# A change to a kernel

A Trainium2 kernel in raw Bass. Each change is traced through the code before it is run; then its result is given, and at the end why.

## The inputs

From the reference program:

~~~python
kernel_name = 'mk_xattn_seq_d1_seqx_r8_1af5b7'
_drawn_inputs = setup_inputs
def setup_inputs(seed: int=0):
    np.random.seed(seed)
    _w = jnp.asarray
    def _rec_inputs():
        import jax
        import jax.numpy as jnp
        _rk = jax.random.key(seed)
        x = -0.0002928 + 1 * jax.random.normal(jax.random.fold_in(_rk, 1), (16, 100, 128), jnp.float32)
        _lenS = 100 - jax.random.randint(jax.random.fold_in(_rk, 7), (16,), 0, max(1, 100 // 4) + 1, jnp.int32)
        _lenS2 = 1444 - jax.random.randint(jax.random.fold_in(_rk, 8), (16,), 0, max(1, 1444 // 4) + 1, jnp.int32)
        _ctx_1024P = jax.random.normal(jax.random.fold_in(_rk, 11), (16, 16, 128), jnp.float32)
        _ctx_1024c = jax.random.dirichlet(jax.random.fold_in(_rk, 511), 0.3 * jnp.ones((16,), jnp.float32), (16, 1444))
        _ctx_1024t = jnp.einsum('bsk,bkd->bsd', _ctx_1024c, _ctx_1024P)
        _ctx_1024t = _ctx_1024t * jax.lax.rsqrt(jnp.mean(jnp.square(_ctx_1024t)) + 1e-12) * 0.953939
        ctx_1024 = -1.39393e-06 + 0.999914 * (_ctx_1024t + 0.3 * jax.random.normal(jax.random.fold_in(_rk, 611), (16, 1444, 128), jnp.float32))
        return (x, ctx_1024)
    x, ctx_1024 = _rec_inputs()
    def _L0_xattn_setup():
        import jax, jax.numpy as jnp
        import numpy as np
        NUM_HEADS = 16
        NEG = jnp.float32(-2 ** 32 + 1)
        key = jax.random.key(seed)
        ks = jax.random.split(key, 6)
        B, S, D = (2, 256, 128)
        init = (2.0 / (D + D)) ** 0.5
        return {'queries': jax.random.normal(ks[0], (B, S, D), jnp.float32), 'keys': jax.random.normal(ks[1], (B, S, D), jnp.float32), 'values': jax.random.normal(ks[2], (B, S, D), jnp.float32), 'Wq': jax.random.normal(ks[3], (D, D), jnp.float32) * init, 'bq': jnp.zeros((D,), jnp.float32), 'Wk': jax.random.normal(ks[4], (D, D), jnp.float32) * init, 'bk': jnp.zeros((D,), jnp.float32), 'Wv': jax.random.normal(ks[5], (D, D), jnp.float32) * init, 'bv': jnp.zeros((D,), jnp.float32)}
    _L0_xattn_all = _L0_xattn_setup()
    _L0_xattn_in = {k: v for k, v in _L0_xattn_all.items() if k in ('Wq', 'bq', 'Wk', 'bk', 'Wv', 'bv')}
    del _L0_xattn_all
    return {'x': x, 'ctx_1024': ctx_1024, 'L0_xattn_Wq': _L0_xattn_in['Wq'], 'L0_xattn_bq': _L0_xattn_in['bq'], 'L0_xattn_Wk': _L0_xattn_in['Wk'], 'L0_xattn_bk': _L0_xattn_in['bk'], 'L0_xattn_Wv': _L0_xattn_in['Wv'], 'L0_xattn_bv': _L0_xattn_in['bv']}
def setup_inputs(seed=0):
    import zlib
    import numpy as np
    out = dict(_drawn_inputs(seed))
    spreads = {'L0_xattn_bq': (0.0, 0.8), 'L0_xattn_bk': (0.0, 2.0), 'L0_xattn_bv': (0.0, 0.1)}
    factors = {}
    for name, (base, spread) in spreads.items():
        noise = np.random.default_rng([zlib.crc32(name.encode()), seed]).standard_normal(out[name].shape)
        drawn = base * np.exp(spread * noise) if base else spread * noise
        out[name] = jnp.asarray(drawn.astype(out[name].dtype))
    for name, factor in factors.items():
        out[name] = (out[name] * factor).astype(out[name].dtype)
    return out
~~~

## The kernel

This version passes the check below. Parts that the changes do not touch are left out, as marked.

~~~python
from contextlib import ExitStack
import concourse.bass as bass
from concourse import mybir
F32 = mybir.dt.float32
F32R = mybir.dt.float32r
I32 = mybir.dt.int32
ALU = mybir.AluOpType
ACT = mybir.ActivationFunctionType
AX = mybir.AxisListType
P = 128
BANK = 512
SLOTS = 4
HEADS = 16
QUAD = 4
PAIR = 2
VCOLS = 32
SCORE_SLOTS = 3
PROB_SLOTS = 4
LEAD = 2
SHIFT = 40.0
BOUND_LIMIT = 100.0
DEN_FLOOR = 1e-30
WARM_UPS = 9
NEG = float(2 ** 32)
def attention(
    nc: bass.Bass,
    x: bass.AP,
    xT: bass.AP,
    ctxT: bass.AP,
    Wq: bass.AP,
    bq: bass.AP,
    Wk: bass.AP,
    bk: bass.AP,
    Wv: bass.AP,
    bv: bass.AP,
    out: bass.AP,
):
    B, SQ, D = x.shape
    SK = ctxT.shape[2]
    DH = D // HEADS
    SCALE = 1.0 / DH ** 0.5
    KT = -(-SK // P)
    SKP = KT * P
    QUADS = HEADS // QUAD
    PAIRS = HEADS // PAIR
    HALVES = 2
    HALF_PAIRS = PAIRS // HALVES
    HALF_QUADS = QUADS // HALVES
    UNITS = KT * HALVES
    QCOLS = QUAD * SQ
    PCOLS = PAIR * SQ
    VW = D + 1
    VGROUP = 3
    VGROUPS = KT // VGROUP
    KCHUNKS = SKP // BANK
    QB = 4
    QGROUPS = B // QB
    assert D == P and DH * QUAD == 32 and VGROUP * VW <= BANK and HALF_PAIRS * VCOLS == P
    assert LEAD * HALF_QUADS == VGROUPS and UNITS % SCORE_SLOTS == 0 and UNITS % PROB_SLOTS == 0 and B % 2 == 0 and B % QB == 0
    assert QB * SQ <= BANK and 2 * QB * SQ <= SK and QGROUPS <= QUADS and QCOLS <= BANK and HALVES * PCOLS <= BANK
    KPIECES = 2
    Q_BANKS = (0, 5, 6, 7)
    K_BANKS = (1, 2, 3)
    V_BANKS = (0, 1, 2, 3)
    Q_SPREAD_BANK = 4
    K_SPREAD_BANKS = (4, 5, 6, 7)
    REPLICAS = SLOTS * QUADS
    Q_HIGH_AT, Q_LOW_AT, K_HIGH_AT, K_LOW_AT, SELECTOR_SLOTS = 0, 2, 6, 7, 11
    ctx = ExitStack()
    with ctx:
        def sb(name, shape, dt=F32):
            return ctx.enter_context(nc.sbuf_tensor(name, shape, dt))
        def sem(name):
            return ctx.enter_context(nc.semaphore(name))
        wq_sb = sb("wq_sb", [P, D])
        wk_sb = sb("wk_sb", [P, D])
        wv_sb = sb("wv_sb", [P, VW])
        bq_sb = sb("bq_sb", [P, 1])
        bk_sb = sb("bk_sb", [P, 1])
        bv_sb = sb("bv_sb", [P, D])
        ident = sb("ident", [P, P])
        blockmask = sb("blockmask", [P, QUAD])
        selectors = sb("selectors", [P, QUADS, SELECTOR_SLOTS, 32], F32R)
        shift_sb = sb("shift_sb", [P, 1])
        unused = sb("unused", [P, 1])
        keyT = sb("keyT", [P, 2, SKP])
        queryT = sb("queryT", [P, B * SQ])
        query_rep = sb("query_rep", [P, QUADS, B * SQ], F32R)
        query_bd = sb("query_bd", [P, 2, QUADS, QCOLS], F32R)
        k_raw = sb("k_raw", [P, SKP])
        k_cent = sb("k_cent", [P, SKP])
        k_high = sb("k_high", [P, SK], F32R)
        k_low = sb("k_low", [P, SK], F32R)
        k_parts = sb("k_parts", [P, 2, QUADS, SKP], F32R)
        k_chunk_max = sb("k_chunk_max", [P, KCHUNKS])
        k_max = sb("k_max", [P, 2])
        v_biased = sb("v_biased", [P, 2, VGROUP, D])
        keep = sb("keep", [P, KT])
        values = sb("values", [P, 2, KT, PAIRS, VCOLS])
        probs = sb("probs", [P, PROB_SLOTS, HALF_QUADS, QCOLS])
        o_sb = sb("o_sb", [P, HALVES * PCOLS])
        inv_den = sb("inv_den", [SQ, HALVES * PAIR, HALF_PAIRS])
        o_norm = sb("o_norm", [SQ, D])
        x_sb = sb("x_sb", [SQ, B, D])
        q_sum = sb("q_sum", [SQ, B])
        q_mask = sb("q_mask", [SQ, B])
        out_sb = sb("out_sb", [SQ, B, D])
        q_max = sb("q_max", [P, B])
        head_sum = sb("head_sum", [P, HEADS])
        ones = sb("ones", [P, P])
        bound_terms = sb("bound_terms", [P, B])
        kept_keys = sb("kept_keys", [P, B])
        batch_checks = sb("batch_checks", [B, 4])
        bounded = sb("bounded", [1, 1], I32)
        g_keys = k_raw
        g_keep = k_cent
        g_values = values[:, 0].rearrange("p a b c -> p (a b c)")[:, 0:KT * D].rearrange("p (n w) -> p n w", w=D)
        g_mask = probs[:].rearrange("p a b c -> p (a b c)")[:, 0:SKP]
        g_scores = probs[:].rearrange("p a b c -> p (a b c)")[0:SQ, SKP:2 * SKP]
        g_probsT = values[:, 1].rearrange("p a b c -> p (a b c)")[:, 0:KT * P].rearrange("p (n q) -> p n q", q=P)
        g_query = o_sb[:, 0:SQ]
        g_out = o_norm
        g_stat = sb("g_stat", [SQ, 4])
        xT_sb = values[:, 1].rearrange("p a b c -> p (a b c)")[:, 0:B * SQ]
        q_high = k_parts[:, 1, 0:QGROUPS, 0:QB * SQ]
        q_low = k_parts[:, 1, 0:QGROUPS, QB * SQ:2 * QB * SQ]
        psum = ctx.enter_context(nc.psum_tensor("psum", [P, SCORE_SLOTS * HALF_QUADS + 2, BANK], F32))
        scores_ps = psum[:, 0:SCORE_SLOTS * HALF_QUADS, :].rearrange("p (a b) c -> p a b c", b=HALF_QUADS)
        o_ps = psum[:, SCORE_SLOTS * HALF_QUADS, :]
        work_ps = psum[:, SCORE_SLOTS * HALF_QUADS + 1, :]
        first_xT_loaded = sem("first_xT_loaded")
        xT_loaded = sem("xT_loaded")
        wq_loaded = sem("wq_loaded")
# ... lines 134 to 151 left out
        first_q_selected = sem("first_q_selected")
        first_q_spread = sem("first_q_spread")
        first_k_selected = sem("first_k_selected")
        first_k_spread = sem("first_k_spread")
        q_replicated = sem("q_replicated")
        q_masked = sem("q_masked")
        first_projected = sem("first_projected")
        first_evacuated = sem("first_evacuated")
        work_filled = sem("work_filled")
        work_free = sem("work_free")
# ... lines 162 to 201 left out
        WORKS = KCHUNKS + VGROUPS
        def works_before(b):
            return 0 if isinstance(b, int) and b == 0 else (WORKS + 1) * b - 1
        def pairs_loop(eng, first, last, body):
            with nc.Fori(0, (last - first) // 2, engines=[eng.engine], hint_back_edge=True) as i:
                for k in range(2):
                    body(first + k + 2 * i, (first + k) % 2)
        def general_path(eng, body, after=lambda: None):
            eng.wait_ge(path_chosen, 1)
            passed = eng.value_load(bounded[0:1, 0:1], min_val=0, max_val=B)
            with eng.If(passed < B):
                with nc.Fori(0, B, engines=[eng.engine]) as b:
                    body(b)
                after()
        def row(ap, b):
            return ap[b] if isinstance(b, int) else ap[bass.ds(b, 1)].rearrange("a p n -> (a p) n")
        block = ctx.enter_context(nc.Block())
        @block.sync
        def _(sp):
            def load_keys(b, parity):
                sp.dma_start(keyT[:, parity, 0:SK], row(ctxT, b)).then_inc(key_loaded[parity], 16)
            def replicate(parity, source, slots):
                for t in range(QUADS):
                    for s in slots:
                        sp.dma_start(k_parts[32 * s:32 * s + 32, parity, t, 0:SK].bitcast(F32),
                                     source[32 * t:32 * t + 32, :].bitcast(F32)).then_inc(k_replicated, 16)
            def spread_keys(b, parity):
                sp.wait_ge(k_high_ready, b + 1)
                replicate(parity, k_high, (0, 2))
                sp.wait_ge(k_low_ready, b + 1)
                replicate(parity, k_low, (1, 3))
            def store(b):
                sp.wait_ge(out_ready, b + 1)
                src = out_sb[:, b, :] if isinstance(b, int) else \
                    out_sb[:, bass.ds(b, 1), :].rearrange("q a d -> q (a d)")
                sp.dma_start(row(out, b), src).then_inc(out_stored, 16)
            sp.dma_start(wk_sb[:], Wk).then_inc(wk_loaded, 16)
            for c in range(KCHUNKS):
                end = min((c + 1) * BANK, SK)
                sp.dma_start(keyT[:, 0, c * BANK:end], ctxT[0][:, c * BANK:end]
                             ).then_inc(first_keys_loaded[c], 16)
            sp.dma_start(wv_sb[:, 0:D], Wv).then_inc(wv_loaded, 16)
# ... lines 244 to 246 left out
            for ready, count, source, slots in ((q_relued, 2 * QGROUPS, q_high, (0, 1)), (q_split, 3, q_low, (2, 3))):
                sp.wait_ge(ready, count)
                for t in range(QUADS):
                    for n in slots:
                        sp.dma_start(
                            query_rep[32 * n:32 * n + 32, t, :].rearrange("p (g n) -> p g n", n=QB * SQ).bitcast(F32),
                            source[32 * t:32 * t + 32].bitcast(F32)).then_inc(q_replicated, 16)
            def batch(b, parity, more=True, before=True):
                if more:
                    if before:
                        sp.wait_ge(work_free, works_before(b))
                    else:
                        sp.wait_ge(first_evacuated, KCHUNKS + VGROUPS)
                    load_keys(b + 2, parity)
                if before:
                    sp.wait_ge(scores_ready, UNITS * b)
                else:
                    sp.wait_ge(first_q_selected, 1)
                    sp.wait_ge(q_replicated, 16 * REPLICAS)
                spread_keys(b + 1, 1 - parity)
                if before:
                    store(b - 1)
# ... lines 269 to 275 left out
            def general(b):
                sp.dma_start(keyT[:, 0, 0:SK], row(ctxT, b)).then_inc(g_loaded, 16)
                sp.wait_ge(g_out_made, b + 1)
                sp.dma_start(row(out, b), g_out[:]).then_inc(g_stored, 16)
            general_path(sp, general, lambda: sp.wait_ge(g_stored, 16 * B))
        @block.gpsimd
        def _(pool):
# ... lines 283 to 289 left out
            nc.gpsimd.affine_select(out=selectors[:], in_=selected, compare_op=ALU.is_equal, fill=0.0, base=0,
                                    pattern=[[-32, QUADS], [0, SELECTOR_SLOTS], [-1, 32]], channel_multiplier=1
                                    ).then_inc(selecting, 1)
            nc.gpsimd.memset(blockmask[:], 1.0).then_inc(mask_step, 1)
            pool.wait_ge(mask_step, 1)
            for s in range(SLOTS):
                part = blockmask[32 * s:32 * s + 32, :]
                nc.gpsimd.affine_select(out=part, in_=part, compare_op=ALU.is_ge, fill=0.0, base=0,
                                        pattern=[[-DH, QUAD]], channel_multiplier=1).then_inc(mask_step, 1)
            pool.wait_ge(mask_step, 1 + SLOTS)
            for s in range(SLOTS):
                part = blockmask[32 * s:32 * s + 32, :]
                nc.gpsimd.affine_select(out=part, in_=part, compare_op=ALU.is_ge, fill=0.0, base=DH - 1,
                                        pattern=[[DH, QUAD]], channel_multiplier=-1).then_inc(mask_step, 1)
            pool.wait_ge(mask_step, 1 + 2 * SLOTS)
            nc.gpsimd.memset(keyT[:, :, SK:SKP], 0.0).then_inc(pads_zeroed, 1)
            nc.gpsimd.memset(wv_sb[:, D:VW], 1.0).then_inc(pads_zeroed, 1)
            nc.gpsimd.memset(ident[:], 0.0).then_inc(ident_ready, 1)
            pool.wait_ge(ident_ready, 1)
            nc.gpsimd.affine_select(out=ident[:], in_=ident[:], compare_op=ALU.not_equal, fill=1.0, base=0,
                                    pattern=[[-1, P]], channel_multiplier=1).then_inc(ident_ready, 1)
            pool.wait_ge(ident_ready, 2)
            nc.gpsimd.memset(values[:, 0, :, :, PAIR * DH + 1:], 0.0).then_inc(values_zeroed, 1)
            nc.gpsimd.memset(k_parts[:, :, :, SK:SKP].bitcast(F32), 0.0).then_inc(pads_zeroed, 1)
            nc.gpsimd.memset(head_sum[:], 1.0).then_inc(selectors_ready, 1)
            pool.wait_ge(selectors_ready, 1)
            nc.gpsimd.affine_select(out=head_sum[:], in_=head_sum[:], compare_op=ALU.is_ge, fill=0.0, base=0,
                                    pattern=[[-DH, HEADS]], channel_multiplier=1).then_inc(selectors_ready, 1)
            pool.wait_ge(selectors_ready, 2)
            nc.gpsimd.affine_select(out=head_sum[:], in_=head_sum[:], compare_op=ALU.is_ge, fill=0.0,
                                    base=DH - 1, pattern=[[DH, HEADS]], channel_multiplier=-1
                                    ).then_inc(selectors_ready, 1)
            pool.wait_ge(q_projected, QGROUPS)
            nc.gpsimd.memset(values[:, 1, :, :, PAIR * DH + 1:], 0.0).then_inc(values_zeroed, 1)
        @block.scalar
        def _(act):
            act.dma_start(wq_sb[:], Wq).then_inc(wq_loaded, 16)
            act.dma_start(xT_sb[:, 0:QB * SQ].rearrange("p (b q) -> p b q", b=QB), xT[:, 0:QB, :]
                          ).then_inc(first_xT_loaded, 16)
            act.dma_start(bq_sb[:], bq).then_inc(bq_loaded, 16)
            act.dma_start(bk_sb[:], bk).then_inc(bk_loaded, 16)
            act.dma_start(xT_sb[:, QB * SQ:].rearrange("p (b q) -> p b q", q=SQ), xT[:, QB:, :]
                          ).then_inc(xT_loaded, 16)
            def relu_queries(g):
                act.wait_ge(q_projected, g + 1)
                for target in (queryT[:, g * QB * SQ:(g + 1) * QB * SQ], q_high[:, g, :]):
                    nc.scalar.activation(target, psum[:, Q_BANKS[g], 0:QB * SQ], ACT.Relu, bias=bq_sb[:]
                                         ).then_inc(q_relued, 1)
            act.wait_ge(consts_ready, 1)
            nc.scalar.activation(unused[:], shift_sb[:], ACT.Exp).then_inc(table_loaded, 1)
            act.wait_ge(bq_loaded, 16)
            relu_queries(0)
            act.wait_ge(first_q_selected, 1)
            act.wait_ge(mask_step, 1 + 2 * SLOTS)
            for h in range(QUAD):
                nc.scalar.activation(query_bd[:, 0, :, h * SQ:(h + 1) * SQ],
                                     psum[:, Q_SPREAD_BANK, 0:QUADS * SQ].rearrange("p (t q) -> p t q", q=SQ),
                                     ACT.Copy, scale=blockmask[:, h:h + 1]).then_inc(first_q_spread, 1)
            for g in range(1, QGROUPS):
                relu_queries(g)
            for c in range(KCHUNKS):
                end = min((c + 1) * BANK, SK)
                for t in range(QUADS):
                    act.wait_ge(first_k_selected, c * QUADS + t + 1)
                    nc.scalar.activation(k_parts[:, 0, t, c * BANK:end], psum[:, K_SPREAD_BANKS[t], 0:end - c * BANK],
                                         ACT.Copy).then_inc(first_k_spread, 1)
            def batch(b, parity):
                for u in range(UNITS):
                    act.wait_ge(scores_ready, UNITS * b + u + 1)
                    if not isinstance(b, int) or b > 0 or u >= PROB_SLOTS:
                        act.wait_ge(pv_done, UNITS * b + u + 1 - PROB_SLOTS)
                    nc.scalar.activation(probs[:, u % PROB_SLOTS], scores_ps[:, u % SCORE_SLOTS, :, 0:QCOLS],
                                         ACT.Exp, bias=shift_sb[:], scale=SCALE).then_inc(probs_ready, 1)
            batch(0, 0)
            pairs_loop(act, 1, B - 1, batch)
            batch(B - 1, 1)
            def general(b):
                with nc.Fori(0, HEADS, engines=[act.engine]) as h:
                    n = b * HEADS + h
                    act.wait_ge(g_masked, 4 * n + 4)
                    nc.scalar.activation(g_scores[:, 0:SK], g_scores[:, 0:SK], ACT.Exp, bias=g_stat[:, 1:2],
                                         accum_out=g_stat[:, 2:3]).then_inc(g_exped, 1)
            general_path(act, general)
        @block.tensor
        def _(pe):
            def work(index):
                if not isinstance(index, int) or index > 0:
                    pe.wait_ge(work_free, index)
            def project_keys(bank, parity, c, part, parts):
                end = min((c + 1) * BANK, SK)
                step = BANK // parts
                at, to = c * BANK + part * step, min(c * BANK + (part + 1) * step, end)
                return nc.tensor.matmul(bank[:, at - c * BANK:to - c * BANK], wk_sb[:], keyT[:, parity, at:to],
                                        start=True, stop=True)
            def project_values(bank, parity, g, n):
                kt = g * VGROUP + n
                return nc.tensor.matmul(bank[:, n * VW:(n + 1) * VW], keyT[:, parity, kt * P:(kt + 1) * P],
                                        wv_sb[:], start=True, stop=True)
            def transpose_outputs():
                for n in range(HALVES * PAIR):
                    mm = nc.tensor.transpose(work_ps[0:SQ, n * P:(n + 1) * P], o_sb[:, n * SQ:(n + 1) * SQ],
                                             ident[:])
                return mm
            def prepare(b, parity, k, piece, index):
                if k == 0 and piece == 0:
                    pe.wait_ge(key_loaded[parity], 8 * (b - parity) + 16 * parity)
                if piece == 0:
                    work(index)
                if k < KCHUNKS:
                    mm = project_keys(work_ps, parity, k, piece, KPIECES)
                else:
                    mm = project_values(work_ps, parity, k - KCHUNKS, piece)
                if piece == (KPIECES if k < KCHUNKS else VGROUP) - 1:
                    mm.then_inc(work_filled, 1)
            def scores(b, parity, u):
                kt, half = divmod(u, HALVES)
                if u == 0 and isinstance(b, int) and b == 0:
                    pe.wait_ge(first_k_spread, KCHUNKS * QUADS)
                    pe.wait_ge(first_q_spread, QUAD)
                elif u == 0:
                    pe.wait_ge(k_replicated, 16 * REPLICAS * b)
                    pe.wait_ge(qbd_ready, b)
                if not isinstance(b, int) or b > 0 or u >= SCORE_SLOTS:
                    pe.wait_ge(probs_ready, UNITS * b + u + 1 - SCORE_SLOTS)
                for n in range(HALF_QUADS):
                    t = half * HALF_QUADS + n
                    mm = nc.tensor.matmul(scores_ps[:, u % SCORE_SLOTS, n, 0:QCOLS],
                                          k_parts[:, parity, t, kt * P:(kt + 1) * P],
                                          query_bd[:, parity, t, :], start=True, stop=True)
                mm.then_inc(scores_ready, 1)
            def value_products(b, parity, u):
                kt, half = divmod(u, HALVES)
                if u == 0:
                    pe.wait_ge(v_ready, (KT + 1) * (b + 1))
                    if not isinstance(b, int) or b > 0:
                        pe.wait_ge(o_copied, b)
                pe.wait_ge(probs_ready, UNITS * b + u + 1)
                for c in range(HALF_PAIRS):
                    n, off = divmod(c * PCOLS, QCOLS)
                    mm = nc.tensor.matmul(
                        o_ps[c * VCOLS:(c + 1) * VCOLS, half * PCOLS:(half + 1) * PCOLS],
                        values[:, parity, kt, half * HALF_PAIRS + c, :],
                        probs[:, u % PROB_SLOTS, n, off:off + PCOLS],
                        start=(u == 0), stop=(kt == KT - 1), skip_group_check=True)
                mm.then_inc(pv_done, 1)
            OUTPUTS = (-1, 0)
            K, V = 0, KCHUNKS
            SIDE_WORK = (
                ((), ((K, 0), (K, 1)), (), (), ((K + 1, 0), (K + 1, 1))),
                ((), ((K + 2, 0), (K + 2, 1)), (), (), (OUTPUTS,)),
                ((), ((V, 0),), ((V, 1),), ((V, 2),), ()),
                ((), ((V + 1, 0),), ((V + 1, 1),), ((V + 1, 2),), ()),
                ((), ((V + 2, 0),), ((V + 2, 1),), ((V + 2, 2),), ()),
                ((), ((V + 3, 0),), ((V + 3, 1),), ((V + 3, 2),), ()),
            )
            GROUP = UNITS // len(SIDE_WORK)
            assert GROUP * len(SIDE_WORK) == UNITS and GROUP <= PROB_SLOTS and GROUP + 1 == len(SIDE_WORK[0])
            def batch(b, parity, first=False, last=False):
                used = works_before(b)
                def side_work(steps):
                    nonlocal used
                    for step in steps:
                        k, piece = step
                        if step == OUTPUTS:
                            if not first:
                                work(used)
                                pe.wait_ge(o_copied, b)
                                transpose_outputs().then_inc(work_filled, 1)
                                used = used + 1
                        elif not last:
                            prepare(b + 1, 1 - parity, k, piece, used)
                            if piece == (KPIECES if k < KCHUNKS else VGROUP) - 1:
                                used = used + 1
                for group, places in enumerate(SIDE_WORK):
                    side_work(places[0])
                    for n in range(GROUP):
                        u = group * GROUP + n
                        if u + LEAD < UNITS:
                            scores(b, parity, u + LEAD)
                        elif not last:
                            scores(b + 1, 1 - parity, u + LEAD - UNITS)
                        side_work(places[1 + n])
                    if last and group == len(SIDE_WORK) // 2:
                        check_batches(used)
                    for n in range(GROUP):
                        value_products(b, parity, group * GROUP + n)
                return used
            def check_batches(used):
                pe.wait_ge(selectors_ready, 3)
                work(used)
                pe.wait_ge(bound_made, B)
                nc.tensor.matmul(work_ps[0:B, 0:HEADS], bound_terms[:], head_sum[:], start=True, stop=True)
                pe.wait_ge(kept_counted, B)
                nc.tensor.matmul(work_ps[0:B, HEADS:HEADS + 1], kept_keys[:], ones[:, 0:1],
                                 start=True, stop=True).then_inc(checks_summed, 1)
                pe.wait_ge(check_step, 4)
                nc.tensor.matmul(work_ps[0:1, 0:1], batch_checks[:, 3:4], ones[0:B, 0:1],
                                 start=True, stop=True).then_inc(checks_summed, 1)
            def project_queries(g):
                nc.tensor.matmul(psum[:, Q_BANKS[g], 0:QB * SQ], wq_sb[:], xT_sb[:, g * QB * SQ:(g + 1) * QB * SQ],
                                 start=True, stop=True).then_inc(q_projected, 1)
            def select(bank, t, high, low, high_at, low_at):
                nc.tensor.matmul(bank, selectors[:, t, high_at:high_at + SLOTS, :], high, start=True, stop=False)
                return nc.tensor.matmul(bank, selectors[:, t, low_at:low_at + SLOTS, :], low, start=False, stop=True)
            pe.wait_ge(ones_ready, 1)
            for _ in range(WARM_UPS):
                nc.tensor.matmul(psum[:, Q_SPREAD_BANK, 0:P], ones[:], ones[:], start=True, stop=True)
            pe.wait_ge(wq_loaded, 16)
            pe.wait_ge(first_xT_loaded, 16)
            project_queries(0)
            pe.wait_ge(wk_loaded, 16)
            for c in range(KCHUNKS):
                pe.wait_ge(first_keys_loaded[c], 16)
                project_keys(psum[:, K_BANKS[c], :], 0, c, 0, 1).then_inc(first_projected, 1)
            pe.wait_ge(selecting, 6)
            pe.wait_ge(q_split, 1)
            for t in range(QUADS):
                mm = select(psum[:, Q_SPREAD_BANK, t * SQ:(t + 1) * SQ], t, q_high[:, 0, 0:SQ], q_low[:, 0, 0:SQ],
                            Q_HIGH_AT, Q_LOW_AT)
            mm.then_inc(first_q_selected, 1)
            pe.wait_ge(xT_loaded, 16)
            for g in range(1, QGROUPS):
                project_queries(g)
            pe.wait_ge(wv_loaded, 32)
            pe.wait_ge(pads_zeroed, 2)
            pe.wait_ge(q_relued, 2)
            for g in range(VGROUPS):
                if g > 0:
                    pe.wait_ge(first_evacuated, g)
                for n in range(VGROUP):
                    mm = project_values(psum[:, V_BANKS[g], :], 0, g, n)
                mm.then_inc(first_projected, 1)
            for c in range(KCHUNKS):
                end = min((c + 1) * BANK, SK)
                if c < KCHUNKS - 1:
                    pe.wait_ge(first_k_low, c + 1)
                else:
                    pe.wait_ge(k_low_ready, 1)
                for t in range(QUADS):
                    if c > 0:
                        pe.wait_ge(first_k_spread, (c - 1) * QUADS + t + 1)
                    elif t > 0:
                        pe.wait_ge(q_relued, 2 * (t + 1))
                    else:
                        pe.wait_ge(first_q_spread, QUAD)
                    select(psum[:, K_SPREAD_BANKS[t], 0:end - c * BANK], t, k_high[:, c * BANK:end],
                           k_low[:, c * BANK:end], K_HIGH_AT, K_LOW_AT).then_inc(first_k_selected, 1)
            pe.wait_ge(pads_zeroed, 3)
            pe.wait_ge(ident_ready, 2)
            for u in range(LEAD):
                pe.wait_ge(first_evacuated, KCHUNKS + (u + 1) * HALF_QUADS)
                scores(0, 0, u)
            batch(0, 0, first=True)
            pairs_loop(pe, 1, B - 1, batch)
            used = batch(B - 1, 1, last=True)
            pe.wait_ge(path_chosen, 1)
            pe.wait_ge(o_copied, B)
            transpose_outputs().then_inc(work_filled, 1)
            def general(b):
                pe.wait_ge(g_loaded, 16 * (b + 1))
                for c in range(KCHUNKS):
                    nc.tensor.matmul(psum[:, c, :], wk_sb[:], keyT[:, 0, c * BANK:(c + 1) * BANK],
                                     start=True, stop=True)
                    nc.tensor.matmul(psum[:, KCHUNKS + c, :], ones[:], keyT[:, 0, c * BANK:(c + 1) * BANK],
                                     start=True, stop=True).then_inc(g_projected, 1)
                pe.wait_ge(g_keys_made, 3 * (b + 1))
                for kt in range(KT):
                    c, n = divmod(kt, BANK // P)
                    nc.tensor.matmul(psum[:, c, n * P:(n + 1) * P], keyT[:, 0, kt * P:(kt + 1) * P],
                                     wv_sb[:, 0:D], start=True, stop=True).then_inc(g_values_projected, 1)
                with nc.Fori(0, HEADS, engines=[pe.engine]) as h:
                    n = b * HEADS + h
                    pe.wait_ge(g_prepared, 2 * (b + 1))
                    pe.wait_ge(g_query_made, n + 1)
                    for c in range(KCHUNKS):
                        mm = nc.tensor.matmul(psum[0:SQ, c, :], g_query, g_keys[:, c * BANK:(c + 1) * BANK],
                                              start=True, stop=True)
                    mm.then_inc(g_scored, 1)
                    pe.wait_ge(g_exped, n + 1)
                    for kt in range(KT):
                        c, m = divmod(kt, BANK // P)
                        mm = nc.tensor.transpose(psum[:, KCHUNKS + c, m * P:m * P + SQ],
                                                 g_scores[:, kt * P:(kt + 1) * P], ident[0:SQ, 0:SQ])
                    mm.then_inc(g_transposed, 1)
                    pe.wait_ge(g_copied, n + 1)
                    for kt in range(KT):
                        mm = nc.tensor.matmul(work_ps[0:SQ, 0:DH], g_probsT[:, kt, 0:SQ],
                                              g_values[:, kt, bass.ds(h * DH, DH)],
                                              start=(kt == 0), stop=(kt == KT - 1))
                    mm.then_inc(g_summed, 1)
            general_path(pe, general)
        @block.vector
        def _(dve):
            v = nc.vector
            def read_keys(b, k0, before=True):
                for c in range(KCHUNKS):
                    end = min((c + 1) * BANK, SK)
                    filled, free, bank = (work_filled, work_free, work_ps) if before else \
                        (first_projected, first_evacuated, psum[:, K_BANKS[c], :])
                    if c == 0 and before:
                        dve.wait_ge(k_high_ready, b)
                        dve.wait_ge(k_cent_ready, b)
                    dve.wait_ge(filled, k0 + c + 1)
                    v.tensor_scalar(k_raw[:, c * BANK:end], bank[:, 0:end - c * BANK], bk_sb[:], None,
                                    ALU.add, ALU.max, accum_out=k_chunk_max[:, c:c + 1]).then_inc(free, 1)
            def max_keys(b, parity, k0, before=True):
                dve.wait_ge(work_free if before else first_evacuated, k0 + KCHUNKS)
                v.tensor_reduce(k_max[:, parity:parity + 1], k_chunk_max[:], AX.X, ALU.max).then_inc(k_max_ready, 1)
                dve.wait_ge(k_max_ready, 2 * b + 1)
                v.tensor_scalar(k_max[:, parity:parity + 1], k_max[:, parity:parity + 1], 0.0, None, ALU.max
                                ).then_inc(k_max_ready, 1)
                dve.wait_ge(k_max_ready, 2 * b + 2)
            def center_keys(target, parity, done):
                v.tensor_scalar(target[:, 0:SK], k_raw[:, 0:SK], 0.0, k_max[:, parity:parity + 1], ALU.max, ALU.subtract
                                ).then_inc(done, 1)
            def low_keys(done, at=slice(0, SK)):
                v.tensor_tensor(k_low[:, at], k_cent[:, at], k_high[:, at].bitcast(F32), ALU.subtract
                                ).then_inc(done, 1)
            def bound_scores(b, parity):
                at = slice(b, b + 1) if isinstance(b, int) else bass.ds(b, 1)
                v.tensor_tensor(bound_terms[:, at], k_max[:, parity:parity + 1], q_max[:, at], ALU.mult
                                ).then_inc(bound_made, 1)
            def finish_values(b, parity, g, index, before=True):
                rows = slice(g * VGROUP, (g + 1) * VGROUP)
                filled, free, bank = (work_filled, work_free, work_ps) if before else \
                    (first_projected, first_evacuated, psum[:, V_BANKS[g], :])
                dve.wait_ge(filled, index + 1)
                work = bank[:, 0:VGROUP * VW].rearrange("p (n w) -> p n w", w=VW)
                v.tensor_scalar(keep[:, rows], work[:, :, D], 0.0, None, ALU.not_equal).then_inc(keep_ready, 1)
                v.tensor_tensor(v_biased[:, g % 2], work[:, :, 0:D],
                                bv_sb[:].unsqueeze(1).to_broadcast([P, VGROUP, D]), ALU.add
                                ).then_inc(free, 1)
                dve.wait_ge(keep_ready, VGROUPS * b + g + 1)
                dve.wait_ge(free, index + 1)
                for n in range(VGROUP):
                    kt = g * VGROUP + n
                    v.tensor_scalar(values[:, parity, kt, :, 0:PAIR * DH],
                                    v_biased[:, g % 2, n].rearrange("p (a w) -> p a w", w=PAIR * DH),
                                    0.0, keep[:, kt:kt + 1], ALU.max, ALU.mult).then_inc(v_ready, 1)
            def finish_keep(b, parity):
                v.tensor_copy(values[:, parity, :, :, PAIR * DH],
                              keep[:].unsqueeze(2).to_broadcast([P, KT, PAIRS])).then_inc(v_ready, 1)
                at = slice(b, b + 1) if isinstance(b, int) else bass.ds(b, 1)
                v.tensor_reduce(kept_keys[:, at], keep[:], AX.X, ALU.add).then_inc(kept_counted, 1)
            def spread_queries(b, parity):
                src = query_rep[:, :, b * SQ:(b + 1) * SQ] if isinstance(b, int) else \
                    query_rep[:, :, bass.ds(b * SQ, SQ)]
                for t in range(QUADS):
                    ins = v.tensor_tensor(
                        query_bd[:, parity, t, :].rearrange("p (h q) -> p h q", h=QUAD),
                        src[:, t].bitcast(F32).unsqueeze(1).to_broadcast([P, QUAD, SQ]),
                        blockmask[:].unsqueeze(2).to_broadcast([P, QUAD, SQ]), ALU.mult)
                ins.then_inc(qbd_ready, 1)
            def copy_outputs(b):
                dve.wait_ge(pv_done, UNITS * (b + 1))
                v.tensor_copy(o_sb[:], o_ps[:, 0:HALVES * PCOLS]).then_inc(o_copied, 1)
            def finish_outputs(b, index):
                dve.wait_ge(work_filled, index + 1)
                t = work_ps[0:SQ, :].rearrange("q (rj c w) -> q rj c w", c=HALF_PAIRS, w=VCOLS)
                v.tensor_scalar(inv_den[:], t[:, :, :, PAIR * DH], DEN_FLOOR, None, ALU.max).then_inc(den_read, 1)
                dve.wait_ge(den_read, b + 1)
                v.reciprocal(inv_den[:], inv_den[:]).then_inc(den_inverted, 1)
                dve.wait_ge(den_inverted, b + 1)
                o = o_norm[:].rearrange("q (r c j d) -> q r c j d", r=HALVES, c=HALF_PAIRS, j=PAIR)
                t = work_ps[0:SQ, :].rearrange("q (r j c w) -> q r j c w", r=HALVES, j=PAIR, w=VCOLS)
                i = inv_den[:].rearrange("q (r j) c -> q r j c", j=PAIR)
                for j, done in ((0, o_half_normed), (1, work_free)):
# ... lines 657 to 660 left out
                dve.wait_ge(work_free, index + 1)
                at = slice(b, b + 1) if isinstance(b, int) else bass.ds(b, 1)
                v.scalar_tensor_tensor(out=out_sb[:, at, :].rearrange("q a d -> q (a d)"), in0=o_norm[:],
                                       scalar=q_mask[:, at], in1=x_sb[:, at, :].rearrange("q a d -> q (a d)"),
                                       op0=ALU.mult, op1=ALU.add).then_inc(out_ready, 1)
            def batch(b, parity, first=False, last=False):
                used = works_before(b)
                if not first:
                    copy_outputs(b - 1)
                if not last:
                    read_keys(b + 1, used)
                    max_keys(b + 1, 1 - parity, used)
                    if first:
                        dve.wait_ge(first_k_selected, KCHUNKS * QUADS)
                    else:
                        dve.wait_ge(k_replicated, 16 * REPLICAS * b)
                    center_keys(k_high, 1 - parity, k_high_ready)
                    used = used + KCHUNKS
                if not first:
                    finish_outputs(b - 1, used)
                    used = used + 1
                if not last:
                    center_keys(k_cent, 1 - parity, k_cent_ready)
                    if first:
                        dve.wait_ge(values_zeroed, 2)
                    finish_values(b + 1, 1 - parity, 0, used)
                    dve.wait_ge(k_high_ready, b + 2)
                    dve.wait_ge(k_cent_ready, b + 2)
                    low_keys(k_low_ready)
                    finish_values(b + 1, 1 - parity, 1, used + 1)
                    if first:
                        dve.wait_ge(mask_step, 1 + 2 * SLOTS)
                        dve.wait_ge(q_replicated, 16 * REPLICAS)
                    spread_queries(b + 1, 1 - parity)
                    if first:
                        max_queries()
                        bound_scores(b, parity)
                    bound_scores(b + 1, 1 - parity)
                    finish_values(b + 1, 1 - parity, 2, used + 2)
                    if first:
                        mask_queries()
                    finish_values(b + 1, 1 - parity, 3, used + 3)
                    finish_keep(b + 1, 1 - parity)
                    used = used + VGROUPS
                return used
            def mask_queries():
                dve.wait_ge(x_loaded, 16)
                v.tensor_reduce(q_sum[:], x_sb[:], AX.X, ALU.add).then_inc(q_masked, 1)
                dve.wait_ge(q_masked, 2)
                v.tensor_scalar(q_mask[:], q_sum[:], 0.0, None, ALU.not_equal).then_inc(q_masked, 1)
                dve.wait_ge(q_masked, 3)
            def max_queries():
                v.tensor_reduce(q_max[:], queryT[:].rearrange("p (b q) -> p b q", b=B), AX.X, ALU.max
                                ).then_inc(q_masked, 1)
                dve.wait_ge(q_masked, 1)
            def low_queries(groups, at):
                relued = queryT[:].rearrange("p (g n) -> p g n", n=QB * SQ)
                v.tensor_tensor(q_low[:, groups, at], relued[:, groups, at], q_high[:, groups, at].bitcast(F32),
                                ALU.subtract).then_inc(q_split, 1)
# ... lines 720 to 729 left out
            for c in range(KCHUNKS):
                low_keys(first_k_low if c < KCHUNKS - 1 else k_low_ready, slice(c * BANK, min((c + 1) * BANK, SK)))
            low_queries(slice(0, 1), slice(SQ, QB * SQ))
            dve.wait_ge(q_relued, 2 * QGROUPS)
# ... lines 734 to 740 left out
            pairs_loop(dve, 1, B - 1, batch)
            used = batch(B - 1, 1, last=True)
            dve.wait_ge(checks_summed, 1)
            v.tensor_reduce(batch_checks[:, 0:1], work_ps[0:B, 0:HEADS], AX.X, ALU.max).then_inc(check_step, 1)
# ... lines 745 to 756 left out
            def flat(ap, parts=P):
                return ap.rearrange("p (c n) -> p c n", n=BANK)
            def general(b):
                at = bass.ds(b, 1)
# ... lines 761 to 768 left out
                for c in range(KCHUNKS):
                    n = BANK // P
                    ins = v.tensor_tensor(g_values[:, c * n:(c + 1) * n, :],
                                          psum[:, c, :].rearrange("p (n w) -> p n w", w=D),
# ... lines 773 to 776 left out
                with nc.Fori(0, HEADS, engines=[dve.engine]) as h:
# ... lines 778 to 795 left out
                    for c in range(KCHUNKS):
                        m = BANK // P
                        ins = v.tensor_copy(g_probsT[:, c * m:(c + 1) * m, 0:SQ],
                                            psum[:, KCHUNKS + c, :].rearrange("p (n q) -> p n q", q=P)[:, :, 0:SQ])
# ... lines 800 to 810 left out
def kernel(**inputs):
# ... lines 812 to 827 left out
    args = [nc.dram_tensor(f"in_{name}", value.shape, mybir.dt.from_np(value.dtype), kind="ExternalInput").ap()
            for name, value in arrays.items()]
    args.append(nc.dram_tensor("out", a["x"].shape, F32, kind="ExternalOutput").ap())
# ... lines 831 to 834 left out
~~~

## The check

Each version is built for the chip and then run in the instruction-level simulator with its race detector on. The run must end, and the outputs must be finite and agree with the reference within bounds. A version can fail by a data race, a semaphore race, a deadlock, NaN or inf, wrong values, a read of memory that it has not written, or a refusal by the build. The simulator fills memory that was never written with NaN and refuses most reads of bytes that still belong to an earlier tile.

## Change 1, to the kernel above

~~~diff
--- before.py
+++ after.py
@@ -15,7 +15,7 @@
 PAIR = 2
 VCOLS = 32
 SCORE_SLOTS = 3
-PROB_SLOTS = 4
+PROB_SLOTS = 6
 LEAD = 2
 SHIFT = 40.0
 BOUND_LIMIT = 100.0
@@ -403,9 +403,10 @@
                     mm.then_inc(work_filled, 1)
             def scores(b, parity, u):
                 kt, half = divmod(u, HALVES)
-                if u == 0 and isinstance(b, int) and b == 0:
-                    pe.wait_ge(first_k_spread, KCHUNKS * QUADS)
-                    pe.wait_ge(first_q_spread, QUAD)
+                if isinstance(b, int) and b == 0:
+                    if half == 0 and kt % (BANK // P) == 0:
+                        pe.wait_ge(first_k_spread, QUADS * (kt * P // BANK + 1))
+                        pe.wait_ge(first_q_spread, QUAD)
                 elif u == 0:
                     pe.wait_ge(k_replicated, 16 * REPLICAS * b)
                     pe.wait_ge(qbd_ready, b)
@@ -435,12 +436,10 @@
             OUTPUTS = (-1, 0)
             K, V = 0, KCHUNKS
             SIDE_WORK = (
-                ((), ((K, 0), (K, 1)), (), (), ((K + 1, 0), (K + 1, 1))),
-                ((), ((K + 2, 0), (K + 2, 1)), (), (), (OUTPUTS,)),
-                ((), ((V, 0),), ((V, 1),), ((V, 2),), ()),
-                ((), ((V + 1, 0),), ((V + 1, 1),), ((V + 1, 2),), ()),
-                ((), ((V + 2, 0),), ((V + 2, 1),), ((V + 2, 2),), ()),
-                ((), ((V + 3, 0),), ((V + 3, 1),), ((V + 3, 2),), ()),
+                ((), ((K, 0),), ((K, 1),), (), (), (), ((K + 1, 0), (K + 1, 1))),
+                ((), ((K + 2, 0),), ((K + 2, 1),), (), (OUTPUTS,), (), ()),
+                ((), ((V, 0),), ((V, 1),), ((V, 2),), (), (), ((V + 1, 0), (V + 1, 1), (V + 1, 2))),
+                ((), ((V + 2, 0),), ((V + 2, 1),), ((V + 2, 2),), (), (), ((V + 3, 0), (V + 3, 1), (V + 3, 2))),
             )
             GROUP = UNITS // len(SIDE_WORK)
             assert GROUP * len(SIDE_WORK) == UNITS and GROUP <= PROB_SLOTS and GROUP + 1 == len(SIDE_WORK[0])
@@ -471,6 +470,8 @@
                         side_work(places[1 + n])
                     if last and group == len(SIDE_WORK) // 2:
                         check_batches(used)
+                    if last and group == len(SIDE_WORK) // 2 + 1:
+                        count_batches()
                     for n in range(GROUP):
                         value_products(b, parity, group * GROUP + n)
                 return used
@@ -482,12 +483,16 @@
                 pe.wait_ge(kept_counted, B)
                 nc.tensor.matmul(work_ps[0:B, HEADS:HEADS + 1], kept_keys[:], ones[:, 0:1],
                                  start=True, stop=True).then_inc(checks_summed, 1)
+            def count_batches():
                 pe.wait_ge(check_step, 4)
                 nc.tensor.matmul(work_ps[0:1, 0:1], batch_checks[:, 3:4], ones[0:B, 0:1],
                                  start=True, stop=True).then_inc(checks_summed, 1)
             def project_queries(g):
                 nc.tensor.matmul(psum[:, Q_BANKS[g], 0:QB * SQ], wq_sb[:], xT_sb[:, g * QB * SQ:(g + 1) * QB * SQ],
                                  start=True, stop=True).then_inc(q_projected, 1)
+            def first_scores(u):
+                pe.wait_ge(first_evacuated, KCHUNKS + (u + 1) * HALF_QUADS)
+                scores(0, 0, u)
             def select(bank, t, high, low, high_at, low_at):
                 nc.tensor.matmul(bank, selectors[:, t, high_at:high_at + SLOTS, :], high, start=True, stop=False)
                 return nc.tensor.matmul(bank, selectors[:, t, low_at:low_at + SLOTS, :], low, start=False, stop=True)
@@ -534,11 +539,12 @@
                         pe.wait_ge(first_q_spread, QUAD)
                     select(psum[:, K_SPREAD_BANKS[t], 0:end - c * BANK], t, k_high[:, c * BANK:end],
                            k_low[:, c * BANK:end], K_HIGH_AT, K_LOW_AT).then_inc(first_k_selected, 1)
+                if c == KCHUNKS - 2:
+                    first_scores(0)
             pe.wait_ge(pads_zeroed, 3)
             pe.wait_ge(ident_ready, 2)
-            for u in range(LEAD):
-                pe.wait_ge(first_evacuated, KCHUNKS + (u + 1) * HALF_QUADS)
-                scores(0, 0, u)
+            for u in range(1, LEAD):
+                first_scores(u)
             batch(0, 0, first=True)
             pairs_loop(pe, 1, B - 1, batch)
             used = batch(B - 1, 1, last=True)
~~~

### Trace

1. Hunks in order.
 - `PROB_SLOTS = 4` becomes 6: `probs`, its slot index, ACT's `pv_done` wait, two asserts.
 - `scores`: for static b = 0, the wait `first_k_spread >= KCHUNKS * QUADS` at u = 0 becomes a stepped wait at half 0, kt % 4 == 0.
 - `SIDE_WORK`: six groups of four become four groups of six, affecting `work_ps`, `work_filled`, `work_free`.
 - `check_batches` is split; `count_batches` runs one group later (`check_step`, `checks_summed`, `work_ps`).
 - `first_scores(u)` is defined; `first_scores(0)` moves into the chunk loop at c == 1, and u = 1 stays after it (`first_evacuated`, PSUM banks 0 to 3).

2. Constants. SQ = 100, SK = 1444, KT = 12, SKP = 1536, UNITS = 24, KCHUNKS = 3, QUADS = 4, QCOLS = 400, HALF_QUADS = 2, VGROUPS = 4. `LEAD * HALF_QUADS == VGROUPS` is 4 == 4, and 24 % 6 is 0. GROUP = 24 // 4 = 6, 6 <= 6, and each `SIDE_WORK` row has 7 entries. All asserts hold.

3. Space. `probs` goes from 12800 to 19200 bytes per partition. The largest others are `k_parts` 49152, `query_rep` 25600, `values` 24576, `query_bd` 12800, `keyT` 12288, the two 6144 key buffers, the two 5776 ones, `x_sb` and `out_sb` 8192 each, `queryT` 6400 and `selectors` 5632. With the small ones the printed total is 204716 bytes. The Trainium skill's SBUF page gives about 208 KiB usable (224 less 16 of scratch), 212992 bytes. About 8 KB remain. The `g_mask` and `g_scores` views end at column 3072 of 4800, so they stay inside `probs`.

4. Does a group of six deadlock between PE and ACT? Group 0 issues `scores` 2 to 7. Unit 7 waits `probs_ready >= 7 + 1 - 3 = 5`, so units 0 to 4 must be exponentiated, and ACT needs no `pv_done` for u < 6. Group 1 issues 8 to 13; unit 13 waits for 11, and ACT's unit 10 waits `pv_done >= 5` while group 0 has produced 6. Group 3 of batch b issues up to unit 1 of b + 1: `probs_ready >= 24(b+1) - 1`, so ACT unit 22, needing `pv_done` of 24b + 17, with 24b + 18 issued. No cycle there. Slot reuse is covered too: ACT's `u + 1 - PROB_SLOTS` names exactly the unit that last used the slot.

5. Does side work still match DVE's order? PE fills K, K+1, K+2, OUTPUTS, V to V+3. DVE runs `read_keys`, `finish_outputs`, then `finish_values` 0 to 3: the same order. `scores(b+1, ., 0)` is now issued at n = 4 of group 3, before V+3. It waits `qbd_ready >= b + 1` and `k_replicated >= 256(b+1)`. `spread_queries` follows `finish_values` 1, and `k_low_ready` follows `finish_values` 0; V and V+1 are filled in group 2. Neither wait needs V+3. `value_products(b+1, ., 0)` waits for `v_ready` of b + 1, and V+3 has been issued by then.

6. The checks in the last batch. `check_batches` runs at group 2, after OUTPUTS in group 1, with `work(used)` guarding `work_ps`. `count_batches` at group 3 keeps `pe.wait_ge(check_step, 4)` before it writes `work_ps[0:1, 0:1]`. With `last` there is no V side work between them, so nothing else enters `work_ps`. The DVE side is partly left out, but its increments of `check_step` follow `dve.wait_ge(checks_summed, 1)`, whose supplier is still issued earlier.

7. `first_scores(0)` inside the loop. It waits `first_evacuated >= 3 + 2 = 5`, so V groups 0 and 1 have left banks 0 and 1, where slot 0 lies. Can this block DVE? The only printed DVE wait on `first_k_selected >= 12` is in `batch(0, first=True)`, after the preamble evacuations. The calls in lines 734 to 740 are left out, so their exact order is not seen. Operands: unit 0 reads `k_parts[:, 0, t, 0:128]`, and `first_k_spread >= 4` covers chunk 0 of all four t. `query_bd` is covered by `first_q_spread >= 4`. Its reads are ordered.

8. Are later chunks' reads of `k_parts` covered? kt = 4 (u = 8) waits 4 * 2 = 8; kt = 8 (u = 16) waits 12. Units between inherit these on PE. The pad columns of kt = 11 follow `pads_zeroed >= 3`. As a guard of the SBUF operand the stepped wait is complete.

9. The removed wait also stood between PE and ACT over PSUM. What else did `first_k_spread >= 12` order? `K_SPREAD_BANKS = (4, 5, 6, 7)`: the chunk 2 selects write banks 4 to 7, columns 0 to 419, and ACT reads them in
 `nc.scalar.activation(k_parts[:, 0, t, c * BANK:end], psum[:, K_SPREAD_BANKS[t], ...]` for increments 9 to 12. `scores_ps` slot 2 is banks 4 and 5. Its first user is `scores(0, 0, 2)`.

10. Trace `scores(0, 0, 2)`. kt = 1, half = 0; kt % 4 is 1, so no `first_k_spread` wait. u = 2 < SCORE_SLOTS and b = 0, so no `probs_ready` wait. PE's strongest earlier `first_k_spread` wait is in chunk 2's selects, `(2 - 1) * 4 + t + 1`, at most 8. That proves chunk 1 was read, not chunk 2.

11. Could another PE wait imply increments 9 and 10? Before unit 2 come `pads_zeroed >= 3` (Pool), `ident_ready >= 2` (Pool) and, for unit 1, `first_evacuated >= 7` (DVE value evacuations). No printed DVE line waits on `first_k_spread`. `batch(0)` starts with empty `places[0]`, so unit 2 is the next PE work. Unit 3 waits `probs_ready >= 1`, which on ACT follows all spreads, but it comes after unit 2.

12. So PE may write bank 4 or 5, all 128 partitions, columns 0 to 399, while ACT still reads, or has not begun to read, the chunk 2 keys for t = 0 and 1. ACT only waits `first_k_selected >= 9` and 10, which PE raised before unit 2. The write and read overlap in bytes with no order in that direction. The Trainium skill's PSUM page makes two engines on one bank and quadrant a collision that the hardware does not arbitrate. Lost keys would also spoil scores, but the unordered pair is met first.

13. Weighing. Slots, side work and the check split hold. The lifted wait leaves the first use of score slot 2 unordered against ACT's chunk 2 reads. The missing edge exists on every schedule, so the race detector is expected to report it, ahead of any wrong value. A deadlock through the unseen DVE preamble is a remote second.

Verdict before the run: it fails with a data race (chance of passing: 5 in 100).

### Result

The version failed with a data race.

~~~text
PsumBankConflict: PSUM bank conflict (core 0): PE WRITE(psum) and the earlier Activation READ(psum) both use PSUM bank 4, partitions 0-31, and nothing orders them: the earlier instruction is Activation instruction #27 and engine PE is only synchronized with Activation instructions through #26.
Prior Instruction I-372 : ACT Activation wait:S[first_k_selected]>=9 out=[dt.float32r@k_parts_set+1024:[[12288, 128], [1, 420]]] in=[dt.float32@psum_set+2048:[[4096, 128], [1, 420]], 0, 1, 0] func=ActivationFunctionType.Copy  update:S[first_k_spread]++1
Current Instruction I-935 :  PE Matmult out=[dt.float32@psum_set+2048:[[4096, 128], [1, 400]]] in=[dt.float32r@query_bd_set:[[3200, 128], [1, 400]], dt.float32r@k_parts_set+128:[[12288, 128], [1, 128]]] start_tensor_calc=True stop_tensor_calc=True tile_size=(128, 128) tile_position=(0, 0) 
~~~

## Trying a fix

Steps 9 to 12 found it: PE's I-935 writes bank 4 while ACT's I-372, chunk 2's t = 0 read, is unordered. Side work (K, 0) next writes bank 7, still read for t = 3. Unit 2 must therefore await `first_k_spread` of 12, not merely 10.

~~~diff
--- before.py
+++ after.py
@@ -405,4 +405,6 @@
                 kt, half = divmod(u, HALVES)
                 if isinstance(b, int) and b == 0:
+                    if u == SCORE_SLOTS - 1:
+                        pe.wait_ge(first_k_spread, KCHUNKS * QUADS)
                     if half == 0 and kt % (BANK // P) == 0:
                         pe.wait_ge(first_k_spread, QUADS * (kt * P // BANK + 1))
~~~

At unit 2 all twelve `first_k_spread` increments are required, so ACT has finished reading banks 4 to 7 before slot 2, `o_ps` or `work_ps` is written. Unit 0 stays inside the chunk loop and unit 1 needs no further guard. The twelve selects are issued earlier and ACT needs nothing from unit 2, so no cycle arises. The remaining risk is a fault in the regrouped side work or the partly unseen checks, which the early stop could have hidden. Chance of passing: 88 in 100.

The patched version passed the check.

The run confirms that a wait for 12 at unit 2 cures the fault in the simulator; the patched version was not run on a chip. "Unit 2 must therefore await" 12 is too strong: 10 covers its banks 4 and 5, with 12 before side work (K, 0) writes bank 7. No run tested that bank alone. Unit 2 gives up overlap with the last two reads, and the later stepped waits become redundant.

## Why change 1 failed

Two engines' accesses to one PSUM bank and quadrant must be ordered: that rule comes from the message. Before the change, the unit 0 wait for all twelve spreads protected these banks. The Trainium skill's PSUM page says that the hardware does not arbitrate such a collision and that reads return wrong data. An early write could also replace the chunk 2 keys. The same missing order could give wrong results on a chip (not run).

The trace in hindsight. Steps 9 to 11 decided it, and they hold: the removed wait's second duty over banks 4 to 7, the missing wait at unit 2, and the bound of 8 on what PE had seen. Step 9 named all four banks, but the trace followed only score slot 2. Step 5 compared the side work with DVE's order and did not ask whether ACT had left bank 7, which is `work_ps`.

Step 7 left the order of the DVE preamble open, because lines 734 to 740 are not printed, and step 6 rested partly on unprinted `check_step` lines. The patched version keeps `first_scores(0)` in the chunk loop, the six slots, the regrouped side work and the split checks, which settles those doubts in the simulator.

To carry over. When a start-up wait is loosened to match the chunks an operand needs, also list the PSUM banks that the wait kept apart. For each bank that another engine is still draining, find the first later matmul that reuses it, side work included, and check which count of that engine's semaphore it has really waited for.
